# A change to a kernel

A Trainium2 kernel in raw Bass. Each change is traced through the code before it is run; then its result is given, and at the end why.

## The inputs

From the reference program:

~~~python
kernel_name = 'mk_perceiver_d1_seqx_r2_05b1f0'
~~~

The reference program's inputs, by name, type and shape:

~~~text
x: float32 [32, 32, 512]
ctx_1024: float32 [32, 257, 512]
mask_1x1xSxS2_ik0: int32 [1, 1, 32, 257]
L0_xattn_W_q: float32 [512, 512]
L0_xattn_b_q: float32 [512]
L0_xattn_W_k: float32 [512, 512]
L0_xattn_b_k: float32 [512]
L0_xattn_W_v: float32 [512, 512]
L0_xattn_b_v: float32 [512]
L0_xattn_W_o: float32 [512, 512]
L0_xattn_b_o: float32 [512]
L0_attn_Wq: float32 [512, 512]
L0_attn_Wk: float32 [512, 512]
L0_attn_Wv: float32 [512, 512]
L0_attn_Wg: float32 [512, 512]
L0_attn_bg: float32 [512]
L0_attn_Wo: float32 [512, 512]
L0_attn_bo: float32 [512]
L0_attn_ln_gamma: float32 [512]
L0_attn_ln_beta: float32 [512]
L0_ffn_W1: float32 [2048, 512]
L0_ffn_b1: float32 [2048]
L0_ffn_W2: float32 [512, 2048]
L0_ffn_b2: float32 [512]
~~~

## The kernel

This version passes the check below. Parts that the changes do not touch are left out, as marked.

~~~python
from contextlib import ExitStack
import numpy as np
import concourse.bass as bass
from concourse import mybir
ALU = mybir.AluOpType
ACT = mybir.ActivationFunctionType
AX_X = mybir.AxisListType.X
F32 = mybir.dt.float32
F32R = mybir.dt.float32r
BF16 = mybir.dt.bfloat16
I32 = mybir.dt.int32
RADD = bass.bass_isa.ReduceOp.add
P = 128
B, S, D = 32, 32, 512
KEYS = 257
KPAD = KEYS + 1
H, DH = 16, 32
C = D // P
HG = P // DH
T = B * S // P
SPT = P // S
FF = 2048
FC = FF // P
SCALE = float(DH) ** -0.5
MASKED = -(2.0 ** 100)
ROUND = 1.5 * 2.0 ** 23
QB = 127.0
ATT_EPS, RET_EPS, QUANT_EPS = 1e-5, 1e-3, 1e-5
BIG = 3.0e38
BASE = 16512
def build_block(nc, x, ctx_t, last_t, mask, head_mask, ident, decay,
                w_xq, w_xk, w_xv, w_xo, w_q, w_k, w_v, w_g, w_o, w_1, w_2,
                b_xq, b_xk, b_xv, b_xo, b_g, b_o, gamma, beta, b_1, b_2, last_values, out):
    with ExitStack() as stack:
        def sb(name, shape, dt, offset):
            return nc.alloc_sbuf_tensor_at(name, [P] + shape, dt, offset=BASE + offset)
        def pair(name, shape, offset):
            size = 4 * int(np.prod(shape))
            return [sb(f"{name}_{p}", shape, F32R, offset + size * i) for i, p in enumerate(("high", "low"))]
        def sem(name):
            return stack.enter_context(nc.semaphore(name))
        K = 1024
        X = sb("X", [T, D], F32, 0)
# ... lines 44 to 48 left out
        def vec(name, shape):
            nonlocal small_at
            t = sb(name, shape, F32, small_at)
            small_at += -(-4 * int(np.prod(shape)) // 32) * 32
            return t
        def norm_vectors(name, n):
            return vec(name + "_stats", [n, 6]), vec(name + "_moments", [n, 2]), vec(name + "_veps", [n]), vec(name + "_rstd", [n])
# ... lines 56 to 59 left out
        nmax, rowsum, rrow = vec("nmax", [C]), vec("rowsum", [C]), vec("rrow", [C])
        bxq, bxk, bxv = vec("bxq", [C]), vec("bxk", [C]), vec("bxv", [C])
        carrier = vec("carrier", [8])
        hmask = vec("hmask", [HG])
        w_sums, w_pairs = vec("w_sums", [2, C]), vec("w_pairs", [2, 2])
        w_both, w_total = vec("w_both", [2]), vec("w_total", [2])
        w_scale, w_inv = vec("w_scale", [2]), vec("w_inv", [2])
# ... lines 67 to 69 left out
        lastT = vec("lastT", [C, B])
        U = 51 * K
        assert small_at <= U
        R = U + 80 * K
        END = 229344 - BASE
        wk, wv = pair("wk", [C, D], U), pair("wv", [C, D], U + 16 * K)
        qT = [pair(f"qT{half}", [C, 512], U + (32 + 16 * half) * K) for half in range(2)]
        OT = sb("OT", [C, B * S], F32, U + 64 * K)
        row_xo = sb("row_xo", [D], F32, U + 64 * K)
        xT = [pair(f"xT{half}", [C, 512], R + 16 * K * half) for half in range(2)]
        wxq = pair("wxq", [C, D], R + 32 * K)
        stage = [sb(f"stage{i}", [C, D], F32, R + 48 * K + 8 * K * i) for i in range(2)]
        xn = sb("xn", [2, D], F32, R + 64 * K)
        vlast = sb("vlast", [D], F32, R + 68 * K)
        ctxs = [pair("ctx0", [C, KPAD], R), pair("ctx1", [C, KPAD], R + 8256)]
        kT = pair("kT", [C, KPAD], R + 16512)
        at = R + 24768
        vals = sb("vals", [2, 2, D], F32, at)
        qbd = [pair("qbd0", [C, HG, S], at + 8 * K), pair("qbd1", [C, HG, S], at + 12 * K)]
        pT = sb("pT", [2, C, P], F32, at + 16 * K)
        last_part, o_sb = sb("last_part", [C, DH], F32, at + 20 * K), sb("o_sb", [C, DH], F32, at + 20 * K + 512)
        mbias = sb("mbias", [KEYS], F32, at + 22 * K)
        assert at + 22 * K + 4 * KEYS <= R + 48 * K
        at = R + 64 * K
# ... lines 94 to 121 left out
        bank = [stack.enter_context(nc.psum_tensor(f"bank{i}", [P, 512], F32)) for i in range(8)]
# ... lines 123 to 129 left out
        inputs_set, exponents_set, residual_biased = sem("inputs_set"), sem("exponents_set"), sem("residual_biased")
        x_stats, x_moments, x_veps, x_rstd = sem("x_stats"), sem("x_moments"), sem("x_veps"), sem("x_rstd")
        x_scaled, x_turned, xT_high, xT_low = sem("x_scaled"), sem("x_turned"), sem("xT_high"), sem("xT_low")
        last_projected, last_kept, last_stored = sem("last_projected"), sem("last_kept"), sem("last_stored")
        q_projected, q_high, q_low = sem("q_projected"), sem("q_high"), sem("q_low")
        context_landed, context_high, context_split = sem("context_landed"), sem("context_high"), sem("context_split")
        last_landed, heads_spread = [sem("last0_landed"), sem("last1_landed")], sem("heads_spread")
        keys_projected, keys_high, keys_low = sem("keys_projected"), sem("keys_high"), sem("keys_low")
        values_projected, values_kept = sem("values_projected"), sem("values_kept")
        scores_ready, scores_masked, exps_ready = sem("scores_ready"), sem("scores_masked"), sem("exps_ready")
        sums_inverted, probs_ready = sem("sums_inverted"), sem("probs_ready")
        probs_turned, probs_kept = sem("probs_turned"), sem("probs_kept")
# ... lines 142 to 168 left out
        def later(n):
            return not isinstance(n, int) or n >= 1
        def hold(dve, place, signal, value):
            dve.wait_ge(signal, value)
            dve.memset(carrier[:, place:place + 1], 0.0)
        def chunked(w):
            return w.rearrange("(c p) n -> p c n", p=P)
        def product(pe, to, left, right):
            for c in range(C):
                for i, j in ((0, 0), (0, 1), (1, 0)):
                    last = pe.matmul(to, left(i, c), right(j, c), start=(c == 0 and i + j == 0),
                                     stop=(c == C - 1 and i == 1))
            return last
        staged_weights = [(w_xq, wxq), (w_xk, wk), (w_xv, wv), (w_xo, wxo)] + [
            (w, wt[n]) for w, n in ((w_q, "q"), (w_k, "k"), (w_o, "o"))]
        small = [(bxq[:, :], b_xq), (bxk[:, :], b_xk), (bxv[:, :], b_xv),
                 (hmask[:, :], head_mask), (lastT[:, :, :], last_t.rearrange("c p b -> p c b")),
                 (row_xo[:, :], b_xo.unsqueeze(0).broadcast_to([P, D]))]
        small += [(mask_i[S * j:S * (j + 1), :], mask) for j in range(HG)]
        tail_rows = [(dec[:, :, :, :], decay)]
        tail_rows += [(r[:, :], v.unsqueeze(0).broadcast_to([P, D])) for r, v in (
            (row_gamma, gamma), (row_beta, beta), (row_bg, b_g), (row_bo, b_o), (row_b2, b_2))]
        def staged_ready(eng, n):
            eng.wait_ge(stage_landed[n % 2], 16 * (n // 2 + 1))
        O_BANK = (0, 1, 7)
        QKVG_BANK = (0, 1, 3, 2)
        S_BANK = (5, 6, 3, 1)
        UP_BANK = (5, 6, 3, 4)
        @block.sync
        def _(sp):
            def load_weight(n):
                if n >= 2:
                    sp.wait_ge(weights_low, n - 1)
                    if n == 4:
                        sp.wait_ge(last_projected, 1)
                sp.dma_start(stage[n % 2][:, :, :], chunked(staged_weights[n][0])).then_inc(stage_landed[n % 2], 16)
            def load_tokens(k):
                part = slice(2 * k, 2 * k + 2)
                sp.dma_start(X[:, part, :], x.rearrange("(t p) d -> p t d", p=P)[:, part, :]).then_inc(x_landed[k], 16)
# ... lines 208 to 213 left out
            load_weight(2)
            sp.wait_ge(inputs_set, 2)
            sp.dma_start(raw[:, :, 0:KEYS], ctx_t[:, :, 0, :].rearrange("c p k -> p c k")).then_inc(context_landed, 16)
            sp.wait_ge(last_kept, 1)
            sp.dma_start(last_values, vlast[0:B, :].rearrange("b (j w) -> b j w", j=HG)).then_inc(last_stored, 16)
            sp.wait_ge(last_stored, 16)
            def load_last(b, par):
                sp.dma_start(v_last[par][:, :, :],
                             last_values[bass.ds(b, 1), :, :].rearrange("b j w -> (b j) w").unsqueeze(1).broadcast_to(
                                 [HG, S, C * DH])).then_inc(last_landed[par], 16)
# ... lines 224 to 232 left out
            with sp.Fori(1, B // 2) as i:
                load(2 * i, 0)
                load(2 * i + 1, 1)
            sp.wait_ge(ffn_step, 24)
            load_weight(3)
            load_weight(4)
            sp.wait_ge(heads_spread, B)
            for w, n in ((w_v, "v"), (w_g, "g")):
                sp.dma_start(placed[n][:, :, :], chunked(w)).then_inc(placed_landed[n], 16)
            load_weight(5)
            load_weight(6)
            sp.wait_ge(OT_kept, B)
            for dst, src in tail_rows:
                sp.dma_start(dst, src).then_inc(rows_landed, 16)
# ... lines 247 to 253 left out
        def _(pe):
# ... lines 255 to 261 left out
            def project_queries(n):
                half, g = n // C, n % C
                if g == 0:
                    pe.wait_ge(xT_low, (half + 1) * C)
                if n >= C:
                    pe.wait_ge(q_low, n - C + 1)
                product(pe, bank[4 + n % 4][:, :], lambda i, c: wxq[i][:, c, g * P:(g + 1) * P],
                        lambda j, c: xT[half][j][:, c, :]).then_inc(q_projected, 1)
            pe.wait_ge(ident_landed, 16)
            for t in range(C):
# ... lines 272 to 289 left out
            def project_keys(b, par):
                pe.wait_ge(context_split, b + 1)
                for m in range(C):
                    if m == 0 and later(b):
                        pe.wait_ge(keys_low, 4 * b)
                    if m in (1, 2) and later(b):
                        pe.wait_ge(values_kept, 2 * b - 2 + m)
                    if m == 3:
                        pe.wait_ge(keys_low, 4 * b + 1)
                    product(pe, bank[m % 3][:, 0:KPAD], lambda i, c: wk[i][:, c, m * P:(m + 1) * P],
                            lambda j, c: ctxs[par][j][:, c, :]).then_inc(keys_projected, 1)
            def project_values(b, par, half):
                pe.wait_ge(keys_low, 4 * b + 2 + half)
                product(pe, bank[1 + half][:, :], lambda i, c: ctxs[par][i][:, c, half * P:(half + 1) * P],
                        lambda j, c: wv[j][:, c, :]).then_inc(values_projected, 1)
            def score(b, par):
                pe.wait_ge(heads_spread, 2 * b + 2)
                pe.wait_ge(keys_low, 4 * b + 4)
                if later(b):
                    pe.wait_ge(probs_kept, 2 * b)
                for g in range(C):
                    for i, j in ((0, 0), (0, 1), (1, 0)):
                        last = pe.matmul(bank[4 + g][:, 0:KPAD], qbd[par][i][:, g, :, :].rearrange("p j q -> p (j q)"),
                                         kT[j][:, g, :], start=(i + j == 0), stop=(i == 1))
                    last.then_inc(scores_ready, 1)
            def turn(b):
                pe.wait_ge(probs_ready, 4 * b + 4)
                for half in range(2):
                    for g in range(C):
                        last = pe.transpose(bank[4 + half][:, g * P:(g + 1) * P],
                                            probs[:, g, half * P:(half + 1) * P], idf[:, :])
                    last.then_inc(probs_turned, 1)
            def mix(b, par):
                pe.wait_ge(probs_kept, 2 * b + 2)
                pe.wait_ge(values_kept, 2 * b + 2)
                if later(b):
                    pe.wait_ge(OT_kept, b)
                for g in range(C):
                    for half in range(2):
                        for j in range(HG):
                            h = HG * g + j
                            last = pe.matmul(bank[3][DH * j:DH * (j + 1), g * DH:(g + 1) * DH],
                                             pT[:, half, g, j * S:(j + 1) * S], vals[:, par, half, h * DH:(h + 1) * DH],
                                             start=(half == 0), stop=(half == 1))
                last.then_inc(mixed, 1)
            def turn_mixed(b):
                pe.wait_ge(mixed_kept, b + 1)
                pe.transpose(bank[3][:, P:2 * P], o_sb[:, :, :].rearrange("p g w -> p (g w)"), idf[:, :]).then_inc(mixed_turned, 1)
            def sequence(b, par):
                project_keys(b, par)
                if later(b - 1):
                    turn_mixed(b - 2)
                project_values(b, par, 0)
                if later(b):
                    turn(b - 1)
                project_values(b, par, 1)
                if later(b):
                    mix(b - 1, 1 - par)
                score(b, par)
            sequence(0, 0)
# ... lines 350 to 422 left out
            def turn_retained(t):
                pe.wait_ge(rT_kept, t + 1)
                for c in range(C):
                    last = pe.transpose(bank[7][:, c * P:(c + 1) * P], rT_sb[:, c, :], idf[:, :])
                last.then_inc(r_turned, 1)
# ... lines 428 to 518 left out
        def _(act):
# ... lines 520 to 522 left out
            def split_weight(n):
                staged_ready(act, n)
                act.activation(staged_weights[n][1][0][:, :, :], stage[n % 2][:, :, :], ACT.Copy).then_inc(weights_high, 1)
            def x_high(t):
                act.wait_ge(x_turned, t + 1)
                act.activation(xT[t // C][0][:, :, t % C * P:(t % C + 1) * P], bank[t % 2][:, :].rearrange("p (c n) -> p c n", c=C),
                               ACT.Copy).then_inc(xT_high, 1)
            def queries_high(n):
                half, g = n // C, n % C
                act.wait_ge(q_projected, n + 1)
                act.activation(qT[half][0][:, g, :], bank[4 + n % 4][:, :], ACT.Identity,
                               bias=bxq[:, g:g + 1]).then_inc(q_high, 1)
            for t in range(C):
                x_high(t)
                if t == 1:
                    split_weight(0)
            act.wait_ge(small_landed, 16 * len(small))
            for k in range(2):
                queries_high(k)
                x_high(4 + 2 * k)
                x_high(5 + 2 * k)
            queries_high(2)
            queries_high(3)
            split_weight(1)
            queries_high(4)
            queries_high(5)
            split_weight(2)
            act.wait_ge(last_projected, 1)
            act.activation(vlast[0:B, :].rearrange("b (j g w) -> b g j w", j=HG, g=C),
                           bank[3][0:B, :].rearrange("b (g j w) -> b g j w", g=C, j=HG), ACT.Copy).then_inc(last_kept, 1)
            queries_high(6)
            queries_high(7)
            def keep_keys(b, m):
                act.wait_ge(keys_projected, 4 * b + m + 1)
                act.activation(kT[0][:, m, :], bank[m % 3][:, 0:KPAD], ACT.Identity,
                               bias=bxk[:, m:m + 1]).then_inc(keys_high, 1)
            def exponentiate(b, g):
                act.wait_ge(scores_masked, 4 * b + g + 1)
                act.activation(probs[:, g, :], probs[:, g, :], ACT.Exp, bias=nmax[:, g:g + 1], scale=-1.0,
                               accum_out=rowsum[:, g:g + 1]).then_inc(exps_ready, 1)
            def keep_values(b, par, half):
                act.wait_ge(values_projected, 2 * b + half + 1)
                act.activation(vals[:, par, half, :], bank[1 + half][:, :], ACT.Copy).then_inc(values_kept, 1)
            def keep_turned(b):
                for half in range(2):
                    act.wait_ge(probs_turned, 2 * b + half + 1)
                    act.activation(pT[:, half, :, :], bank[4 + half][:, :].rearrange("p (g n) -> p g n", g=C), ACT.Copy).then_inc(probs_kept, 1)
            def sequence(b, par):
                if later(b):
                    exponentiate(b - 1, 0)
                    exponentiate(b - 1, 1)
                keep_keys(b, 0)
                if later(b):
                    exponentiate(b - 1, 2)
                    exponentiate(b - 1, 3)
                for m in range(1, C):
                    keep_keys(b, m)
                keep_values(b, par, 0)
                if later(b):
                    keep_turned(b - 1)
                keep_values(b, par, 1)
# ... lines 584 to 596 left out
                sequence(2 * i, 0)
                sequence(2 * i + 1, 1)
            sequence(B - 2, 0)
            act.wait_ge(heads_spread, 2 * B)
            split_weight(3)
            sequence(B - 1, 1)
            def tokens_high(t):
                act.wait_ge(t_turned, t + 1)
                act.activation(tT[0][:, :, :], bank[2][:, :].rearrange("p (c n) -> p c n", c=C), ACT.Copy).then_inc(tT_high, 1)
            def output_high(k):
                part = slice(256 * k, 256 * k + 256)
# ... lines 608 to 610 left out
            def split_placed(n):
                act.wait_ge(placed_landed[n], 16)
                act.activation(wt[n][0][:, :, :], placed[n][:, :, :], ACT.Copy).then_inc(placed_high, 1)
# ... lines 614 to 630 left out
            def keep_projected(t, n):
                act.wait_ge(t_projected, 4 * t + n + 1)
                act.activation((q_sb, k_sb, v_sb)[n][:, :], bank[QKVG_BANK[n]][:, :], ACT.Copy).then_inc(qkv_kept, 1)
            def keep_queries_keys(t):
                for n, (to, kept) in enumerate(((tqT, tqT_kept), (tkT, tkT_kept))):
                    act.wait_ge(qk_turned, 2 * t + n + 1)
                    act.activation(to[:, :, :], bank[n][:, :].rearrange("p (c n) -> p c n", c=C), ACT.Copy).then_inc(kept, 1)
            def activate_hidden(t, n):
                act.wait_ge(h_biased, 4 * t + n + 1)
                part = h_sb[:, n * 512:(n + 1) * 512]
                act.activation(part, part, ACT.Gelu).then_inc(h_active, 1)
            def gated_high(t):
                act.wait_ge(g_turned, t + 1)
                act.activation(gT[0][:, :, :], bank[2][:, :].rearrange("p (c n) -> p c n", c=C), ACT.Copy,
                               scale=0.5).then_inc(gT_high, 1)
            def keep_hidden(t, half):
                act.wait_ge(h_turned, 2 * t + half + 1)
                act.activation(hqT[:, half * FC // 2:(half + 1) * FC // 2, :],
                               bank_b[5 + half][:, :].rearrange("p (c n) -> p c n", n=P), ACT.Copy).then_inc(hT_kept, 1)
            def keep_quantised(t):
                act.wait_ge(y_turned, t + 1)
                act.activation(yqT[:, :, :], bank_b[0][:, 0:D].rearrange("p (c n) -> p c n", c=C), ACT.Copy).then_inc(yT_kept, 1)
# ... lines 653 to 695 left out
        def _(pool):
# ... lines 697 to 711 left out
            pool.wait_ge(x_scaled, T)
            pool.tensor_tensor(X[:, :, :], X[:, :, :], row_xo[:, :].unsqueeze(1).broadcast_to([P, T, D]),
                               ALU.add).then_inc(residual_biased, 1)
            pool.wait_ge(q_low, 2 * C)
            def spread_heads(b, par, half):
                if later(b - 1):
                    pool.wait_ge(scores_ready, 4 * (b - 1))
                for i in range(2):
                    source = qT[half][i][:, :, bass.ds(b * S - 512 * half, S)].bitcast(F32).unsqueeze(2).broadcast_to([P, C, HG, S])
                    pool.tensor_tensor(qbd[par][i][:, :, :, :], source,
                                       hmask[:, :].unsqueeze(1).unsqueeze(3).broadcast_to([P, C, HG, S]),
                                       ALU.mult).then_inc(heads_spread, 1)
            w1_chunks = [w_1[c * P:(c + 1) * P, :] for c in range(C)]
            w2_chunks = [w_2[c * 512:(c + 1) * 512, :].rearrange("(f p) d -> p f d", p=P) for c in range(C)]
            chunks = (w1_chunks + w2_chunks) * 2
            flat = [s[:, :, :].rearrange("p c n -> p (c n)") for s in stage]
            def load_chunk(n):
                to = stage[n % 2][:, :, :] if chunks[n].ndim == 3 else flat[n % 2]
                pool.dma_start(to, chunks[n]).then_inc(ffn_landed[n % 2], 16)
            def chunk_ready(n):
                pool.wait_ge(ffn_landed[n % 2], 16 * (n // 2 + 1))
            def pass_chunk(n):
                pool.wait_ge(ffn_summed, n + 1)
                load_chunk(n + 2)
            def scale_weights():
                steps = (
                    lambda: pool.tensor_tensor(w_pairs[:, :, :], w_sums[:, :, 0:2], w_sums[:, :, 2:4], ALU.add),
                    lambda: pool.tensor_tensor(w_both[:, :], w_pairs[:, :, 0], w_pairs[:, :, 1], ALU.add),
                    lambda: pool.partition_all_reduce(w_total[:, :], w_both[:, :], P, RADD),
                    lambda: pool.tensor_scalar(w_scale[:, :], w_total[:, :], 1.0 / (FF * D), QUANT_EPS, ALU.mult, ALU.max),
                    lambda: pool.tensor_tensor(w_inv[:, :], w_scale[:, :], minus_one[:, :], ALU.pow))
                for n, step in enumerate(steps):
                    step().then_inc(ffn_scaled, 1)
                    pool.wait_ge(ffn_scaled, n + 1)
            def quantise_chunk(n, between):
                m = n - 8
                chunk_ready(n)
                at = flat[n % 2]
                to = w1q[:, m, :] if m < C else w2q[:, 4 * (m - C):4 * (m - C + 1), :].rearrange("p f d -> p (f d)")
                pool.tensor_scalar(at, at, w_inv[:, m // C:m // C + 1], ROUND, ALU.mult, ALU.add).then_inc(ffn_step, 1)
                pool.wait_ge(ffn_step, 3 * m + 1)
                pool.tensor_scalar(at, at, ROUND, 1.0, ALU.subtract, ALU.min).then_inc(ffn_step, 1)
                pool.wait_ge(ffn_step, 3 * m + 2)
                between()
                pool.tensor_scalar(to, at, -1.0, None, ALU.max).then_inc(ffn_step, 1)
                pool.wait_ge(ffn_step, 3 * m + 3)
                if n + 2 < 16:
                    load_chunk(n + 2)
            spread_heads(0, 0, 0)
            spread_heads(1, 1, 0)
            pool.wait_ge(weights_low, 3)
            pool.wait_ge(last_projected, 1)
            load_chunk(0)
            load_chunk(1)
            for n in range(8):
                spread_heads(2 + n, n % 2, 0)
                pass_chunk(n)
            scale_weights()
            for n in range(8, 16):
                half = (2 * n - 6) // 16
                spread_heads(2 * n - 6, 0, half)
                quantise_chunk(n, lambda: spread_heads(2 * n - 5, 1, half))
            with pool.Fori(13, B // 2) as i:
                spread_heads(2 * i, 0, 1)
                spread_heads(2 * i + 1, 1, 1)
            def add_bias(t):
                pool.wait_ge(t_scaled, t + 1)
                at = X[:, bass.ds(t, 1), :].rearrange("p t d -> p (t d)")
                pool.tensor_tensor(at, at, row_bo[:, :], ALU.add).then_inc(t_rebiased, 1)
            def deviations(t):
                invert_deviation(t_norm, eps_ln, 1, t + 2, t_moments, t_veps, t_rstd, t + 1)
# ... lines 783 to 797 left out
        def _(dve):
            def split_weight(n):
                dve.wait_ge(weights_high, n + 1)
                high, low = staged_weights[n][1]
                dve.tensor_tensor(low[:, :, :], stage[n % 2][:, :, :], high[:, :, :].bitcast(F32),
                                  ALU.subtract).then_inc(weights_low, 1)
            def measure_x(k):
                dve.wait_ge(x_landed[k], 16)
                for t in (2 * k, 2 * k + 1):
                    dve.bn_stats(x_norm[0][:, t, :], X[:, t, :]).then_inc(x_stats, 1)
                for t in (2 * k, 2 * k + 1):
                    dve.wait_ge(x_stats, t + 1)
                    dve.bn_aggr(x_norm[1][:, t, :], x_norm[0][:, t, :]).then_inc(x_moments, 1)
            def scale_x(t):
                dve.wait_ge(x_rstd, t // 2 + 1)
                dve.wait_ge(x_moments, t + 1)
                if t >= 2:
                    dve.wait_ge(x_turned, t - 1)
                dve.tensor_scalar(xn[:, t % 2, :], X[:, t, :], x_norm[1][:, t, 0:1], x_norm[3][:, t:t + 1],
                                  ALU.subtract, ALU.mult).then_inc(x_scaled, 1)
            def x_low(t):
                dve.wait_ge(xT_high, t + 1)
                high, low = [part[:, :, t % C * P:(t % C + 1) * P] for part in xT[t // C]]
                dve.tensor_tensor(low, bank[t % 2][:, :].rearrange("p (c n) -> p c n", c=C),
                                  high.bitcast(F32), ALU.subtract).then_inc(xT_low, 1)
            def queries_low(n):
                half, g = n // C, n % C
                dve.wait_ge(q_high, n + 1)
                dve.scalar_tensor_tensor(out=qT[half][1][:, g, :], in0=bank[4 + n % 4][:, :], scalar=bxq[:, g:g + 1],
                                         in1=qT[half][0][:, g, :].bitcast(F32), op0=ALU.add, op1=ALU.subtract).then_inc(q_low, 1)
            def split_context(b, par):
                dve.wait_ge(context_landed, 16 * b + 16)
                if later(b - 1):
                    dve.wait_ge(values_projected, 2 * (b - 1))
                high, low = ctxs[par]
                dve.tensor_copy(high[:, :, :], raw[:, :, :]).then_inc(context_high, 1)
                dve.wait_ge(context_high, b + 1)
                dve.tensor_tensor(low[:, :, :], raw[:, :, :], high[:, :, :].bitcast(F32),
                                  ALU.subtract).then_inc(context_split, 1)
# ... lines 837 to 853 left out
            measure_x(3)
            scale_x(4)
            scale_x(5)
            queries_low(0)
            x_low(4)
            scale_x(6)
            x_low(5)
            scale_x(7)
            queries_low(1)
            x_low(6)
            x_low(7)
            queries_low(2)
            queries_low(3)
            split_weight(1)
            queries_low(4)
            queries_low(5)
            split_weight(2)
            split_context(0, 0)
            queries_low(6)
            queries_low(7)
            dve.tensor_copy(mbias[:, :], mbias_early[:, :]).then_inc(inputs_set, 1)
            dve.wait_ge(inputs_set, 4)
            dve.wait_ge(residual_biased, 1)
            def mask_scores(b, g):
                if g == 0 and later(b):
                    hold(dve, 5, last_weighed, b)
                hold(dve, g, scores_ready, 4 * b + g + 1)
                dve.tensor_tensor_reduce(out=probs[:, g, :], in0=bank[4 + g][:, 0:KEYS], in1=mbias[:, :], scale=-SCALE,
                                         scalar=BIG, op0=ALU.add, op1=ALU.min,
                                         accum_out=nmax[:, g:g + 1]).then_inc(scores_masked, 1)
            def keep_keys_low(b, m):
                dve.wait_ge(keys_high, 4 * b + m + 1)
                dve.scalar_tensor_tensor(out=kT[1][:, m, :], in0=bank[m % 3][:, 0:KPAD], scalar=bxk[:, m:m + 1],
                                         in1=kT[0][:, m, :].bitcast(F32), op0=ALU.add, op1=ALU.subtract).then_inc(keys_low, 1)
            def invert_sums(b, pair_):
                dve.wait_ge(exps_ready, 4 * b + 2 * pair_ + 2)
                part = slice(2 * pair_, 2 * pair_ + 2)
                dve.reciprocal(rrow[:, part], rowsum[:, part]).then_inc(sums_inverted, 1)
            def normalise(b, g):
                dve.wait_ge(sums_inverted, 2 * b + g // 2 + 1)
                dve.tensor_scalar(probs[:, g, :], probs[:, g, :], rrow[:, g:g + 1], None, ALU.mult).then_inc(probs_ready, 1)
# ... lines 895 to 906 left out
            def keep_output(b):
                dve.wait_ge(mixed_turned, b + 1)
                dve.tensor_tensor(OT[:, :, bass.ds(b * S, S)], bank[3][:, P:2 * P].rearrange("p (j q) -> p j q", j=HG),
                                  bxv[:, :].unsqueeze(2).broadcast_to([P, HG, S]), ALU.add).then_inc(OT_kept, 1)
# ... lines 911 to 917 left out
            def sequence(b, par, nth, more=True):
                if later(b):
                    for g in range(C):
                        mask_scores(b - 1, g)
                keep_keys_low(b, 0)
                keep_keys_low(b, 1)
                if later(b):
                    invert_sums(b - 1, 0)
                    normalise(b - 1, 0)
                    normalise(b - 1, 1)
                keep_keys_low(b, 2)
                if later(b):
                    invert_sums(b - 1, 1)
                    normalise(b - 1, 2)
                    normalise(b - 1, 3)
                keep_keys_low(b, 3)
                if later(b - 1):
                    keep_output(b - 2)
                if more:
                    split_context(b + 1, 1 - par)
                else:
                    split_weight(3)
                if later(b):
                    weigh_last(b - 1, 1 - par, nth + par - 1)
                    keep_mixed(b - 1)
# ... lines 943 to 949 left out
            def tile(t):
                return X[:, bass.ds(t, 1), :].rearrange("p t d -> p (t d)")
            def moments_of(source, norm, stats, moments, n, place):
                dve.bn_stats(norm[0][:, 0, :], source).then_inc(stats, 1)
                hold(dve, place, stats, n)
                dve.bn_aggr(norm[1][:, 0, :], norm[0][:, 0, :]).then_inc(moments, 1)
# ... lines 956 to 962 left out
            def tokens_low(t):
                dve.wait_ge(tT_high, t + 1)
                dve.tensor_tensor(tT[1][:, :, :], bank[2][:, :].rearrange("p (c n) -> p c n", c=C),
                                  tT[0][:, :, :].bitcast(F32), ALU.subtract).then_inc(tT_low, 1)
# ... lines 967 to 976 left out
            def add_output(t):
                dve.wait_ge(o_projected, t + 1)
                dve.tensor_tensor(X[:, t, :], X[:, t, :], bank[O_BANK[t % 3]][:, :], ALU.add).then_inc(o_added, 1)
# ... lines 980 to 1032 left out
            def gate(t):
                dve.wait_ge(t_projected, 4 * t + 4)
                dve.tensor_tensor(z_sb[:, :], bank[QKVG_BANK[3]][:, :], row_bg[:, :], ALU.add).then_inc(gates_biased, 1)
            def finish_gate(t):
                dve.wait_ge(tanh_ready, t + 1)
                dve.scalar_tensor_tensor(out=z_sb[:, :], in0=th_sb[:, :], scalar=1.0, in1=z_sb[:, :],
                                         op0=ALU.add, op1=ALU.mult).then_inc(gates_ready, 1)
# ... lines 1040 to 1049 left out
            def scale_hidden(t, parts, measured, scales):
                dve.wait_ge(h_measured, measured)
                dve.tensor_reduce(scales[:, 0:1], h_max[:, 0:parts], AX_X, ALU.max).then_inc(h_step, 1)
                quantiser(scales, h_step, t, 1)
# ... lines 1054 to 1072 left out
            def add_forward(t, part=h_sb[:, 0:D], scales=h_quant, place=7):
                dve.wait_ge(ffn_projected, t + 1)
                dve.scalar_tensor_tensor(out=part, in0=bank[place][:, :], scalar=scales[:, 3:4],
                                         in1=row_b2[:, :], op0=ALU.mult, op1=ALU.add).then_inc(ffn_biased, 1)
                dve.wait_ge(ffn_biased, t + 1)
                dve.tensor_tensor(tile(t), tile(t), part, ALU.add).then_inc(out_ready, 1)
                dve.wait_ge(out_ready, t + 1)
# ... lines 1080 to 1156 left out
            add_forward(T - 1, part=r_sb[:, :])
def shape_constants():
    ident = np.eye(P, dtype=np.float32)
    head_mask = np.repeat(np.eye(HG, dtype=np.float32), DH, axis=0)
    gammas = 1.0 - 2.0 ** (-5.0 - np.arange(H, dtype=np.float64))
    s, t = np.meshgrid(np.arange(P), np.arange(P), indexing="ij")
    seen = (s // S == t // S) & (t >= s)
    decay = np.where(seen[None], gammas[:, None, None] ** np.maximum(t - s, 0)[None], 0.0) / np.sqrt(float(DH))
    decay = decay.reshape(C, HG, P, P).transpose(2, 1, 0, 3)
    return ident, head_mask, np.ascontiguousarray(decay.astype(np.float32))
def layout(inputs):
    f = {n: np.asarray(a) for n, a in inputs.items()}
    ident, head_mask, decay = shape_constants()
    ctx = f["ctx_1024"]
    def by_place(a):
        return a.reshape(C, HG, DH, -1).transpose(1, 0, 2, 3).reshape(D, -1)
    turned = ctx.transpose(2, 0, 1).reshape(C, P, B, KEYS)
    arrays = {
        "x": f["x"].reshape(B * S, D), "ctx_t": turned, "last_t": turned[:, :, :, KEYS - 1],
        "mask": f["mask_1x1xSxS2_ik0"].reshape(S, KEYS), "head_mask": head_mask, "ident": ident, "decay": decay,
        "w_xq": f["L0_xattn_W_q"], "w_xk": f["L0_xattn_W_k"], "w_xv": f["L0_xattn_W_v"], "w_xo": by_place(f["L0_xattn_W_o"]),
        "w_q": f["L0_attn_Wq"], "w_k": f["L0_attn_Wk"], "w_v": f["L0_attn_Wv"], "w_g": f["L0_attn_Wg"],
        "w_o": f["L0_attn_Wo"], "w_1": f["L0_ffn_W1"].T, "w_2": f["L0_ffn_W2"].T,
        "b_xq": f["L0_xattn_b_q"].reshape(C, P).T, "b_xk": f["L0_xattn_b_k"].reshape(C, P).T,
        "b_xv": by_place(f["L0_xattn_b_v"]).reshape(C, P).T, "b_xo": f["L0_xattn_b_o"], "b_g": f["L0_attn_bg"],
        "b_o": f["L0_attn_bo"], "gamma": f["L0_attn_ln_gamma"], "beta": f["L0_attn_ln_beta"],
        "b_1": f["L0_ffn_b1"], "b_2": f["L0_ffn_b2"],
    }
    return {n: np.ascontiguousarray(a) for n, a in arrays.items()}
def kernel(**inputs):
# ... lines 1187 to 1190 left out
    args = {n: nc.dram_tensor(f"in_{n}", a.shape, mybir.dt.from_np(a.dtype), kind="ExternalInput").ap()
            for n, a in arrays.items()}
    last_values = nc.dram_tensor("last_values", (B, HG, C * DH), F32, kind="Internal").ap()
    out = nc.dram_tensor("out", (B * S, D), F32, kind="ExternalOutput").ap()
    build_block(nc, last_values=last_values, out=out, **args)
# ... lines 1196 to 1198 left out
~~~

## The check

Each version is built for the chip and then run in the instruction-level simulator with its race detector on. The run must end, and the outputs must be finite and agree with the reference within bounds. A version can fail by a data race, a semaphore race, a deadlock, NaN or inf, wrong values, a read of memory that it has not written, or a refusal by the build. The simulator fills memory that was never written with NaN and refuses most reads of bytes that still belong to an earlier tile.

## Change 1, to the kernel above

~~~diff
--- before.py
+++ after.py
@@ -28,7 +28,7 @@
 ATT_EPS, RET_EPS, QUANT_EPS = 1e-5, 1e-3, 1e-5
 BIG = 3.0e38
 BASE = 16512
-def build_block(nc, x, ctx_t, last_t, mask, head_mask, ident, decay,
+def build_block(nc, x, ctx_t, last_t, mask, ident, decay,
                 w_xq, w_xk, w_xv, w_xo, w_q, w_k, w_v, w_g, w_o, w_1, w_2,
                 b_xq, b_xk, b_xv, b_xo, b_g, b_o, gamma, beta, b_1, b_2, last_values, out):
     with ExitStack() as stack:
@@ -60,7 +60,6 @@
         nmax, rowsum, rrow = vec("nmax", [C]), vec("rowsum", [C]), vec("rrow", [C])
         bxq, bxk, bxv = vec("bxq", [C]), vec("bxk", [C]), vec("bxv", [C])
         carrier = vec("carrier", [8])
-        hmask = vec("hmask", [HG])
         w_sums, w_pairs = vec("w_sums", [2, C]), vec("w_pairs", [2, 2])
         w_both, w_total = vec("w_both", [2]), vec("w_total", [2])
         w_scale, w_inv = vec("w_scale", [2]), vec("w_inv", [2])
@@ -73,7 +72,7 @@
         R = U + 80 * K
         END = 229344 - BASE
         wk, wv = pair("wk", [C, D], U), pair("wv", [C, D], U + 16 * K)
-        qT = [pair(f"qT{half}", [C, 512], U + (32 + 16 * half) * K) for half in range(2)]
+        qT = [sb(f"qT{half}", [C, 512], F32, U + (32 + 16 * half) * K) for half in range(2)]
         OT = sb("OT", [C, B * S], F32, U + 64 * K)
         row_xo = sb("row_xo", [D], F32, U + 64 * K)
         xT = [pair(f"xT{half}", [C, 512], R + 16 * K * half) for half in range(2)]
@@ -82,10 +81,10 @@
         xn = sb("xn", [2, D], F32, R + 64 * K)
         vlast = sb("vlast", [D], F32, R + 68 * K)
         ctxs = [pair("ctx0", [C, KPAD], R), pair("ctx1", [C, KPAD], R + 8256)]
-        kT = pair("kT", [C, KPAD], R + 16512)
+        kT = sb("kT", [C, KEYS], F32, R + 16512)
         at = R + 24768
         vals = sb("vals", [2, 2, D], F32, at)
-        qbd = [pair("qbd0", [C, HG, S], at + 8 * K), pair("qbd1", [C, HG, S], at + 12 * K)]
+        qs = [sb(f"qs{i}", [C, S], F32, at + 8 * K + 512 * i) for i in range(2)]
         pT = sb("pT", [2, C, P], F32, at + 16 * K)
         last_part, o_sb = sb("last_part", [C, DH], F32, at + 20 * K), sb("o_sb", [C, DH], F32, at + 20 * K + 512)
         mbias = sb("mbias", [KEYS], F32, at + 22 * K)
@@ -131,10 +130,10 @@
         x_stats, x_moments, x_veps, x_rstd = sem("x_stats"), sem("x_moments"), sem("x_veps"), sem("x_rstd")
         x_scaled, x_turned, xT_high, xT_low = sem("x_scaled"), sem("x_turned"), sem("xT_high"), sem("xT_low")
         last_projected, last_kept, last_stored = sem("last_projected"), sem("last_kept"), sem("last_stored")
-        q_projected, q_high, q_low = sem("q_projected"), sem("q_high"), sem("q_low")
+        q_projected, q_kept = sem("q_projected"), sem("q_kept")
         context_landed, context_high, context_split = sem("context_landed"), sem("context_high"), sem("context_split")
-        last_landed, heads_spread = [sem("last0_landed"), sem("last1_landed")], sem("heads_spread")
-        keys_projected, keys_high, keys_low = sem("keys_projected"), sem("keys_high"), sem("keys_low")
+        last_landed, queries_picked = [sem("last0_landed"), sem("last1_landed")], sem("queries_picked")
+        keys_projected, keys_kept = sem("keys_projected"), sem("keys_kept")
         values_projected, values_kept = sem("values_projected"), sem("values_kept")
         scores_ready, scores_masked, exps_ready = sem("scores_ready"), sem("scores_masked"), sem("exps_ready")
         sums_inverted, probs_ready = sem("sums_inverted"), sem("probs_ready")
@@ -182,7 +181,7 @@
         staged_weights = [(w_xq, wxq), (w_xk, wk), (w_xv, wv), (w_xo, wxo)] + [
             (w, wt[n]) for w, n in ((w_q, "q"), (w_k, "k"), (w_o, "o"))]
         small = [(bxq[:, :], b_xq), (bxk[:, :], b_xk), (bxv[:, :], b_xv),
-                 (hmask[:, :], head_mask), (lastT[:, :, :], last_t.rearrange("c p b -> p c b")),
+                 (lastT[:, :, :], last_t.rearrange("c p b -> p c b")),
                  (row_xo[:, :], b_xo.unsqueeze(0).broadcast_to([P, D]))]
         small += [(mask_i[S * j:S * (j + 1), :], mask) for j in range(HG)]
         tail_rows = [(dec[:, :, :, :], decay)]
@@ -214,7 +213,7 @@
             load_weight(2)
             sp.wait_ge(inputs_set, 2)
             sp.dma_start(raw[:, :, 0:KEYS], ctx_t[:, :, 0, :].rearrange("c p k -> p c k")).then_inc(context_landed, 16)
-            sp.wait_ge(last_kept, 1)
+            sp.wait_ge(last_kept, 2 * C - 1)
             sp.dma_start(last_values, vlast[0:B, :].rearrange("b (j w) -> b j w", j=HG)).then_inc(last_stored, 16)
             sp.wait_ge(last_stored, 16)
             def load_last(b, par):
@@ -236,7 +235,7 @@
             sp.wait_ge(ffn_step, 24)
             load_weight(3)
             load_weight(4)
-            sp.wait_ge(heads_spread, B)
+            sp.wait_ge(queries_picked, B)
             for w, n in ((w_v, "v"), (w_g, "g")):
                 sp.dma_start(placed[n][:, :, :], chunked(w)).then_inc(placed_landed[n], 16)
             load_weight(5)
@@ -264,7 +263,7 @@
                 if g == 0:
                     pe.wait_ge(xT_low, (half + 1) * C)
                 if n >= C:
-                    pe.wait_ge(q_low, n - C + 1)
+                    pe.wait_ge(q_kept, n - C + 1)
                 product(pe, bank[4 + n % 4][:, :], lambda i, c: wxq[i][:, c, g * P:(g + 1) * P],
                         lambda j, c: xT[half][j][:, c, :]).then_inc(q_projected, 1)
             pe.wait_ge(ident_landed, 16)
@@ -291,26 +290,26 @@
                 pe.wait_ge(context_split, b + 1)
                 for m in range(C):
                     if m == 0 and later(b):
-                        pe.wait_ge(keys_low, 4 * b)
+                        pe.wait_ge(keys_kept, 4 * b)
                     if m in (1, 2) and later(b):
                         pe.wait_ge(values_kept, 2 * b - 2 + m)
                     if m == 3:
-                        pe.wait_ge(keys_low, 4 * b + 1)
+                        pe.wait_ge(keys_kept, 4 * b + 1)
                     product(pe, bank[m % 3][:, 0:KPAD], lambda i, c: wk[i][:, c, m * P:(m + 1) * P],
                             lambda j, c: ctxs[par][j][:, c, :]).then_inc(keys_projected, 1)
             def project_values(b, par, half):
-                pe.wait_ge(keys_low, 4 * b + 2 + half)
+                pe.wait_ge(keys_kept, 4 * b + 2 + half)
                 product(pe, bank[1 + half][:, :], lambda i, c: ctxs[par][i][:, c, half * P:(half + 1) * P],
                         lambda j, c: wv[j][:, c, :]).then_inc(values_projected, 1)
+            def score_inputs(b):
+                pe.wait_ge(queries_picked, b + 1)
+                pe.wait_ge(keys_kept, 4 * b + 4)
             def score(b, par):
-                pe.wait_ge(heads_spread, 2 * b + 2)
-                pe.wait_ge(keys_low, 4 * b + 4)
-                if later(b):
-                    pe.wait_ge(probs_kept, 2 * b)
                 for g in range(C):
-                    for i, j in ((0, 0), (0, 1), (1, 0)):
-                        last = pe.matmul(bank[4 + g][:, 0:KPAD], qbd[par][i][:, g, :, :].rearrange("p j q -> p (j q)"),
-                                         kT[j][:, g, :], start=(i + j == 0), stop=(i == 1))
+                    for r in range(HG):
+                        rows, place = slice(DH * r, DH * (r + 1)), (r + g) % HG
+                        last = pe.matmul(bank[4 + g][S * place:S * (place + 1), 0:KEYS], qs[par][rows, g, :],
+                                         kT[rows, g, :], start=True, stop=True)
                     last.then_inc(scores_ready, 1)
             def turn(b):
                 pe.wait_ge(probs_ready, 4 * b + 4)
@@ -327,7 +326,7 @@
                 for g in range(C):
                     for half in range(2):
                         for j in range(HG):
-                            h = HG * g + j
+                            h = HG * g + (j - g) % HG
                             last = pe.matmul(bank[3][DH * j:DH * (j + 1), g * DH:(g + 1) * DH],
                                              pT[:, half, g, j * S:(j + 1) * S], vals[:, par, half, h * DH:(h + 1) * DH],
                                              start=(half == 0), stop=(half == 1))
@@ -343,6 +342,7 @@
                 if later(b):
                     turn(b - 1)
                 project_values(b, par, 1)
+                score_inputs(b)
                 if later(b):
                     mix(b - 1, 1 - par)
                 score(b, par)
@@ -527,35 +527,39 @@
                 act.wait_ge(x_turned, t + 1)
                 act.activation(xT[t // C][0][:, :, t % C * P:(t % C + 1) * P], bank[t % 2][:, :].rearrange("p (c n) -> p c n", c=C),
                                ACT.Copy).then_inc(xT_high, 1)
-            def queries_high(n):
+            def keep_queries(n):
                 half, g = n // C, n % C
                 act.wait_ge(q_projected, n + 1)
-                act.activation(qT[half][0][:, g, :], bank[4 + n % 4][:, :], ACT.Identity,
-                               bias=bxq[:, g:g + 1]).then_inc(q_high, 1)
+                act.activation(qT[half][:, g, :], bank[4 + n % 4][:, :], ACT.Identity,
+                               bias=bxq[:, g:g + 1]).then_inc(q_kept, 1)
             for t in range(C):
                 x_high(t)
                 if t == 1:
                     split_weight(0)
             act.wait_ge(small_landed, 16 * len(small))
             for k in range(2):
-                queries_high(k)
+                keep_queries(k)
                 x_high(4 + 2 * k)
                 x_high(5 + 2 * k)
-            queries_high(2)
-            queries_high(3)
+            keep_queries(2)
+            keep_queries(3)
             split_weight(1)
-            queries_high(4)
-            queries_high(5)
+            keep_queries(4)
+            keep_queries(5)
             split_weight(2)
             act.wait_ge(last_projected, 1)
-            act.activation(vlast[0:B, :].rearrange("b (j g w) -> b g j w", j=HG, g=C),
-                           bank[3][0:B, :].rearrange("b (g j w) -> b g j w", g=C, j=HG), ACT.Copy).then_inc(last_kept, 1)
-            queries_high(6)
-            queries_high(7)
+            for g in range(C):
+                to = vlast[0:B, :].rearrange("b (j g w) -> b g j w", j=HG, g=C)[:, g, :, :]
+                of = bank[3][0:B, :].rearrange("b (g j w) -> b g j w", g=C, j=HG)[:, g, :, :]
+                act.activation(to[:, g:HG, :], of[:, 0:HG - g, :], ACT.Copy).then_inc(last_kept, 1)
+                if g:
+                    act.activation(to[:, 0:g, :], of[:, HG - g:HG, :], ACT.Copy).then_inc(last_kept, 1)
+            keep_queries(6)
+            keep_queries(7)
             def keep_keys(b, m):
                 act.wait_ge(keys_projected, 4 * b + m + 1)
-                act.activation(kT[0][:, m, :], bank[m % 3][:, 0:KPAD], ACT.Identity,
-                               bias=bxk[:, m:m + 1]).then_inc(keys_high, 1)
+                act.activation(kT[:, m, :], bank[m % 3][:, 0:KEYS], ACT.Identity,
+                               bias=bxk[:, m:m + 1]).then_inc(keys_kept, 1)
             def exponentiate(b, g):
                 act.wait_ge(scores_masked, 4 * b + g + 1)
                 act.activation(probs[:, g, :], probs[:, g, :], ACT.Exp, bias=nmax[:, g:g + 1], scale=-1.0,
@@ -597,7 +601,7 @@
                 sequence(2 * i, 0)
                 sequence(2 * i + 1, 1)
             sequence(B - 2, 0)
-            act.wait_ge(heads_spread, 2 * B)
+            act.wait_ge(queries_picked, B)
             split_weight(3)
             sequence(B - 1, 1)
             def tokens_high(t):
@@ -712,15 +716,12 @@
             pool.wait_ge(x_scaled, T)
             pool.tensor_tensor(X[:, :, :], X[:, :, :], row_xo[:, :].unsqueeze(1).broadcast_to([P, T, D]),
                                ALU.add).then_inc(residual_biased, 1)
-            pool.wait_ge(q_low, 2 * C)
-            def spread_heads(b, par, half):
+            pool.wait_ge(q_kept, 2 * C)
+            def pick_queries(b, par, half):
                 if later(b - 1):
                     pool.wait_ge(scores_ready, 4 * (b - 1))
-                for i in range(2):
-                    source = qT[half][i][:, :, bass.ds(b * S - 512 * half, S)].bitcast(F32).unsqueeze(2).broadcast_to([P, C, HG, S])
-                    pool.tensor_tensor(qbd[par][i][:, :, :, :], source,
-                                       hmask[:, :].unsqueeze(1).unsqueeze(3).broadcast_to([P, C, HG, S]),
-                                       ALU.mult).then_inc(heads_spread, 1)
+                pool.tensor_copy(qs[par][:, :, :],
+                                 qT[half][:, :, bass.ds(b * S - 512 * half, S)]).then_inc(queries_picked, 1)
             w1_chunks = [w_1[c * P:(c + 1) * P, :] for c in range(C)]
             w2_chunks = [w_2[c * 512:(c + 1) * 512, :].rearrange("(f p) d -> p f d", p=P) for c in range(C)]
             chunks = (w1_chunks + w2_chunks) * 2
@@ -757,23 +758,23 @@
                 pool.wait_ge(ffn_step, 3 * m + 3)
                 if n + 2 < 16:
                     load_chunk(n + 2)
-            spread_heads(0, 0, 0)
-            spread_heads(1, 1, 0)
+            pick_queries(0, 0, 0)
+            pick_queries(1, 1, 0)
             pool.wait_ge(weights_low, 3)
             pool.wait_ge(last_projected, 1)
             load_chunk(0)
             load_chunk(1)
             for n in range(8):
-                spread_heads(2 + n, n % 2, 0)
+                pick_queries(2 + n, n % 2, 0)
                 pass_chunk(n)
             scale_weights()
             for n in range(8, 16):
                 half = (2 * n - 6) // 16
-                spread_heads(2 * n - 6, 0, half)
-                quantise_chunk(n, lambda: spread_heads(2 * n - 5, 1, half))
+                pick_queries(2 * n - 6, 0, half)
+                quantise_chunk(n, lambda: pick_queries(2 * n - 5, 1, half))
             with pool.Fori(13, B // 2) as i:
-                spread_heads(2 * i, 0, 1)
-                spread_heads(2 * i + 1, 1, 1)
+                pick_queries(2 * i, 0, 1)
+                pick_queries(2 * i + 1, 1, 1)
             def add_bias(t):
                 pool.wait_ge(t_scaled, t + 1)
                 at = X[:, bass.ds(t, 1), :].rearrange("p t d -> p (t d)")
@@ -820,11 +821,6 @@
                 high, low = [part[:, :, t % C * P:(t % C + 1) * P] for part in xT[t // C]]
                 dve.tensor_tensor(low, bank[t % 2][:, :].rearrange("p (c n) -> p c n", c=C),
                                   high.bitcast(F32), ALU.subtract).then_inc(xT_low, 1)
-            def queries_low(n):
-                half, g = n // C, n % C
-                dve.wait_ge(q_high, n + 1)
-                dve.scalar_tensor_tensor(out=qT[half][1][:, g, :], in0=bank[4 + n % 4][:, :], scalar=bxq[:, g:g + 1],
-                                         in1=qT[half][0][:, g, :].bitcast(F32), op0=ALU.add, op1=ALU.subtract).then_inc(q_low, 1)
             def split_context(b, par):
                 dve.wait_ge(context_landed, 16 * b + 16)
                 if later(b - 1):
@@ -854,23 +850,15 @@
             measure_x(3)
             scale_x(4)
             scale_x(5)
-            queries_low(0)
             x_low(4)
             scale_x(6)
             x_low(5)
             scale_x(7)
-            queries_low(1)
             x_low(6)
             x_low(7)
-            queries_low(2)
-            queries_low(3)
             split_weight(1)
-            queries_low(4)
-            queries_low(5)
             split_weight(2)
             split_context(0, 0)
-            queries_low(6)
-            queries_low(7)
             dve.tensor_copy(mbias[:, :], mbias_early[:, :]).then_inc(inputs_set, 1)
             dve.wait_ge(inputs_set, 4)
             dve.wait_ge(residual_biased, 1)
@@ -881,10 +869,6 @@
                 dve.tensor_tensor_reduce(out=probs[:, g, :], in0=bank[4 + g][:, 0:KEYS], in1=mbias[:, :], scale=-SCALE,
                                          scalar=BIG, op0=ALU.add, op1=ALU.min,
                                          accum_out=nmax[:, g:g + 1]).then_inc(scores_masked, 1)
-            def keep_keys_low(b, m):
-                dve.wait_ge(keys_high, 4 * b + m + 1)
-                dve.scalar_tensor_tensor(out=kT[1][:, m, :], in0=bank[m % 3][:, 0:KPAD], scalar=bxk[:, m:m + 1],
-                                         in1=kT[0][:, m, :].bitcast(F32), op0=ALU.add, op1=ALU.subtract).then_inc(keys_low, 1)
             def invert_sums(b, pair_):
                 dve.wait_ge(exps_ready, 4 * b + 2 * pair_ + 2)
                 part = slice(2 * pair_, 2 * pair_ + 2)
@@ -919,18 +903,14 @@
                 if later(b):
                     for g in range(C):
                         mask_scores(b - 1, g)
-                keep_keys_low(b, 0)
-                keep_keys_low(b, 1)
                 if later(b):
                     invert_sums(b - 1, 0)
                     normalise(b - 1, 0)
                     normalise(b - 1, 1)
-                keep_keys_low(b, 2)
                 if later(b):
                     invert_sums(b - 1, 1)
                     normalise(b - 1, 2)
                     normalise(b - 1, 3)
-                keep_keys_low(b, 3)
                 if later(b - 1):
                     keep_output(b - 2)
                 if more:
@@ -1157,23 +1137,23 @@
             add_forward(T - 1, part=r_sb[:, :])
 def shape_constants():
     ident = np.eye(P, dtype=np.float32)
-    head_mask = np.repeat(np.eye(HG, dtype=np.float32), DH, axis=0)
     gammas = 1.0 - 2.0 ** (-5.0 - np.arange(H, dtype=np.float64))
     s, t = np.meshgrid(np.arange(P), np.arange(P), indexing="ij")
     seen = (s // S == t // S) & (t >= s)
     decay = np.where(seen[None], gammas[:, None, None] ** np.maximum(t - s, 0)[None], 0.0) / np.sqrt(float(DH))
     decay = decay.reshape(C, HG, P, P).transpose(2, 1, 0, 3)
-    return ident, head_mask, np.ascontiguousarray(decay.astype(np.float32))
+    return ident, np.ascontiguousarray(decay.astype(np.float32))
 def layout(inputs):
     f = {n: np.asarray(a) for n, a in inputs.items()}
-    ident, head_mask, decay = shape_constants()
+    ident, decay = shape_constants()
     ctx = f["ctx_1024"]
     def by_place(a):
-        return a.reshape(C, HG, DH, -1).transpose(1, 0, 2, 3).reshape(D, -1)
+        heads = a.reshape(C, HG, DH, -1)
+        return np.stack([np.stack([heads[g, (p - g) % HG] for g in range(C)]) for p in range(HG)]).reshape(D, -1)
     turned = ctx.transpose(2, 0, 1).reshape(C, P, B, KEYS)
     arrays = {
         "x": f["x"].reshape(B * S, D), "ctx_t": turned, "last_t": turned[:, :, :, KEYS - 1],
-        "mask": f["mask_1x1xSxS2_ik0"].reshape(S, KEYS), "head_mask": head_mask, "ident": ident, "decay": decay,
+        "mask": f["mask_1x1xSxS2_ik0"].reshape(S, KEYS), "ident": ident, "decay": decay,
         "w_xq": f["L0_xattn_W_q"], "w_xk": f["L0_xattn_W_k"], "w_xv": f["L0_xattn_W_v"], "w_xo": by_place(f["L0_xattn_W_o"]),
         "w_q": f["L0_attn_Wq"], "w_k": f["L0_attn_Wk"], "w_v": f["L0_attn_Wv"], "w_g": f["L0_attn_Wg"],
         "w_o": f["L0_attn_Wo"], "w_1": f["L0_ffn_W1"].T, "w_2": f["L0_ffn_W2"].T,
~~~

### Trace

1. Hunks in the diff's order.
- `head_mask` and `hmask` are removed; the small area shrinks.
- `qT` becomes one F32 tensor per half; `kT` becomes one F32 `[C, KEYS]`; `qbd` is replaced by `qs` (2 x 512 B at `at + 8K`).
- `q_high`/`q_low` become `q_kept`; `heads_spread` becomes `queries_picked`; `keys_high`/`keys_low` become `keys_kept`.
- `small` loses one DMA. SP waits `last_kept` 2C-1 and `queries_picked` B.
- PE: renamed waits, a new `score_inputs`, `score` with 32-row tiles into quadrants of banks 4..7, its `probs_kept` wait removed, and a rotated head index in `mix`.
- ACT: `keep_queries`, `keep_keys`, and `vlast` copied in rotated pieces. Pool: `pick_queries`.
- DVE: every `queries_low` and `keep_keys_low` is removed, each with its wait.
- Host: `by_place` is rotated and `head_mask` dropped.

2. Head places. In `score`, row tile r of group g goes to place (r+g)%4. In `mix`, place j takes head `HG * g + (j - g) % HG`, the inverse: for g=1, r=3 goes to place 0, and j=0 gives (0-1)%4=3. `by_place` puts `heads[g, (p - g) % HG]` at place p, the same map. `vlast` for g=1 takes `to[1:4]` from `of[0:3]` and `to[0:1]` from `of[3:4]`, also the same. The mapping agrees.

3. Count of `last_kept`: g=0 gives 1, g=1..3 give 2 each, 7 in all. SP waits 2*4-1 = 7, so the whole of `vlast` is covered.

4. Are the new matmuls legal? Operands `qs[par][rows, g, :]` and `kT[rows, g, :]` both start at partition 32r; the output starts at 32*place and has 257 fp32 columns, inside one bank. Each matmul has `start=True` on a quadrant of its own, so its clearing touches no other head. Different row tiles do share one bank. The Trainium skill's PSUM page measured the collision for one bank x quadrant; here each bank's quadrants are distinct. The same page quotes AWS's wider warning about row tiles in one bank, so some doubt stays on this point.

5. Does the removed `probs_kept` wait leave banks 4 and 5 open? For b=1, `mix(0)` comes before `score(1)` and waits `probs_kept` 2, the value that `score(1)` formerly waited for. For b=31 it is 62, again equal. Banks 6 and 7 were read by `mask_scores(b-1)`, and `turn(b-1)` waits `probs_ready` 4b. Closed by the waits in `mix` and `turn`.

6. Could `score_inputs` before `mix` block? At b=0 it needs `queries_picked` 1 and `keys_kept` 4; Pool picks 0 and 1 without a score wait. At b=2 it needs pick 3, and `pick_queries(2)` waits `scores_ready` 4, given by `score(0)`. At b=31 the pick waits 120, given by `score(29)`. ACT does four `keep_keys` before `keep_values`, so no cycle arises.

7. Keys banks. Bank 0 for m=0 at b waits `keys_kept` 4b, which includes m=3 of b-1. m=3 waits 4b+1, and values half 0 waits 4b+2, when m=1 has left bank 1. `kT` is overwritten after `keys_projected` 4b+m+1, which comes after `score(b-1)` on PE, where matmuls complete in order. These hold with ACT as the only reader.

8. `qs` lies at R+24768+8192 = R+32960, inside `wxq` (R+32768..R+49152). Pool waits `q_kept` 2C = 8, so all eight projections are done. Closed by `pool.wait_ge(q_kept, 2 * C)`.

9. The removed DVE waits. `split_context(0, 0)` writes ctx0, R..R+8256, over xT[0], read by projections 0..3. The last waits on DVE before it are `weights_high` 3 and `context_landed` 16. ACT runs `split_weight(2)` after `keep_queries(5)`, which waited `q_projected` 6. So projections 0..5 are complete and this write is ordered.

10. Next on DVE: `dve.tensor_copy(mbias[:, :], mbias_early[:, :])`. Where does `mbias` lie? at = R+24768, plus 22*1024 = 22528, gives R+47296; its 1028 bytes end at R+48324. `wxq` low starts at R+32768+8192 = R+40960, and its chunk c=3 at R+47104, ending at R+49152. The overlap is bytes 192..1219 of that chunk, columns 48..304. Column group g=2 is columns 256..383, so columns 256..304 belong to it.

11. Who reads group 2 late? `project_queries(6)` has half 1 and g=2, and `product` reads `wxq[1][:, 3, 256:384]` for (i, j) = (1, 0). It increments `q_projected` to 7. In the old code DVE ran `queries_low(6)` and `queries_low(7)` right before the copy, waiting `q_high` 7 and 8, hence `q_projected` 8. Both are gone.

12. Does another wait give `q_projected` 7? `split_weight(2)` gives 6 only, by step 9. ACT waits for projection 6 in `keep_queries(6)`, after `split_weight(2)` and after the `last_kept` copies; DVE waits on neither `keep_queries(6)` nor the `last_kept` copies before the copy. `context_landed` 16 comes from SP after `load_weight(2)` and `inputs_set` 2. The incrementers of `inputs_set` are partly left out, but the printed `inputs_set` 4 and `residual_biased` waits stand after the copy. Projection 6 itself waits `q_kept` 3 and nothing from the copy. So the PE read and the DVE write have no printed order in either direction.

13. Is the next overlap similar? `split_context(1, 1)` in `sequence(0)` writes ctx1 low up to R+16512, 128 bytes into xT[1] (R+16384 on), read by projections 4..7. The `keep_keys_low(0, m)` waits formerly before it are gone. Its `context_landed` 32 follows SP's `last_kept` wait; whether projections 6 and 7 precede the last-row projection is in left-out lines. This one stays open and is secondary.

14. `split_context(b + 1)` in later trips waits `values_projected` 2b, so ctxs reuse is closed there. `mask_scores` still holds on `scores_ready`.

15. Weighing. The mapping, counts and PSUM reuse hold. The fault found is the `mbias` copy over `wxq` low chunk 3, columns 256..304, unordered with `project_queries(6)`. In time PE probably reads first, so values would likely be right, but a race detector needs an order and none is printed. The forecast is a data race there, with the row tiles in one bank as a lesser doubt of the same class.

Verdict before the run: it fails with a data race (chance of passing: 14 in 100).

### Result

The version failed with a data race.

~~~text
RaceCondition: Single-core race (core 0)
WRITE(mbias_121) without proper synchronization with prior op READ(wxq_low_105) which is PE instruction #120, but this WRITE is only synchronized with PE instructions through #104.
Prior Instruction I-419 :  PE Matmult out=[dt.float32@bank6_set:[[512, 128], [1, 512]]] in=[dt.float32r@xT1_high_102_set+1536:[[2048, 128], [1, 512]], dt.float32r@wxq_low_105_set+1792:[[2048, 128], [1, 128]]] start_tensor_calc=False stop_tensor_calc=True tile_size=(128, 128) tile_position=(0, 0)  update:S[q_projected]++1
Current Instruction I-2920 : DVE TensorCopy out=[dt.float32@mbias_121_set:[[257, 128], [1, 257]]] in=[dt.float32@mbias_early_124_set:[[257, 128], [1, 257]]]  update:S[inputs_set]++1
~~~

## Trying a fix

Steps 10 to 12 found it: DVE I-2920 writes `mbias_121`, and PE I-419 reads `wxq_low_105` at +1792, that is 3*512 + 256, chunk 3 of group 2, into `bank6`. The same missing wait leaves step 13's `split_context(1, 1)` open.

~~~diff
--- before.py
+++ after.py
@@ -860,4 +860,5 @@
             split_weight(2)
             split_context(0, 0)
+            dve.wait_ge(q_projected, 2 * C)
             dve.tensor_copy(mbias[:, :], mbias_early[:, :]).then_inc(inputs_set, 1)
             dve.wait_ge(inputs_set, 4)
~~~

`q_projected` reaches 8 only after every projection, so the wait orders the copy and, later on DVE, `split_context(1, 1)` behind their reads. Projection 7 needs `q_kept` 4 and the `x_low` and weight splits already issued, so no printed cycle appears. The remaining risk is a fault hidden behind this one: a left-out line, or the row tiles that share a score bank. That risk is moderate. Chance of passing: 80 in 100.

The patched version passed the check.

The run confirms that the wait closes the reported race and that the patched version completes, though it was not run on a chip. It cures the fault. The value 7 would order the reported read; with 8 the copy also waits for projection 7, which reads columns 384..511 and so none of the bytes that the copy overwrites. The kernel before the change held the copy back in the same way. A wait on `q_kept` 2C there would order the same reads. That `split_context(1, 1)` was open rested on left-out lines, and no run tested it alone.

## Why change 1 failed

The rule comes from the message: a write must be synchronized with the earlier read of its bytes. Before the change, `queries_low(6)` and `queries_low(7)` gave that order on DVE through `q_high` 7 and 8, which imply `q_projected` 7 and 8. A chip is exposed too: the Trainium skill's architecture page says that engines run in parallel and synchronize only through semaphores.

The trace in hindsight. The forecast was right. Steps 10 to 12 decided it, and they hold: the overlap with chunk 3, then the finding that DVE knows only `q_projected` 6. Step 13 rested on left-out lines of `load` and of PE's order. In the patched version the wait for 8 also precedes `split_context(1, 1)`, so that doubt is absent there; whether it was a fault in the failing version is not run. Step 4's doubt about row tiles in one bank stays open for the chip: the simulator accepts them in the patched version, and within a group each tile has its own quadrant.

To carry over. When a change deletes an engine's instructions together with their waits, list what those waits also ordered for later writes on that engine, and compare the byte ranges of buffers that reuse the space of operands another engine reads.
